# A change to a kernel

A Trainium2 kernel in Tile. Each change is traced through the code before it is run; then its result is given, and at the end why.

## The inputs

From the reference program:

~~~python
kernel_name = 'mk_sandwich_d2_jaxref_r8_7ec8b8'
~~~

The reference program's inputs, by name, type and shape:

~~~text
L0_attn_x: float32 [16, 256, 128]
L0_attn_in_proj_w: float32 [128, 512]
L0_attn_conv_w: float32 [256, 4]
L0_attn_conv_b: float32 [256]
L0_attn_x_proj_w: float32 [256, 40]
L0_attn_dt_proj_w: float32 [8, 256]
L0_attn_dt_proj_b: float32 [256]
L0_attn_A_log: float32 [256, 16]
L0_attn_D_param: float32 [256]
L0_attn_out_proj_w: float32 [256, 128]
L0_ffn_wq: float32 [128, 128]
L0_ffn_bq: float32 [128]
L0_ffn_wk: float32 [128, 128]
L0_ffn_bk: float32 [128]
L0_ffn_wv: float32 [128, 128]
L0_ffn_bv: float32 [128]
L0_ffn_wo: float32 [128, 128]
L0_ffn_bo: float32 [128]
L0_ffn_ln1_g: float32 [128]
L0_ffn_ln1_b: float32 [128]
L0_ffn_ln2_g: float32 [128]
L0_ffn_ln2_b: float32 [128]
L0_ffn_wr: float32 [128, 8]
L0_ffn_w1: float32 [8, 128, 512]
L0_ffn_b1: float32 [8, 512]
L0_ffn_w2: float32 [8, 512, 128]
L0_ffn_b2: float32 [8, 128]
L1_attn_W_qkv: float32 [128, 384]
L1_attn_b_qkv: float32 [384]
L1_attn_W_out: float32 [128, 128]
L1_attn_b_out: float32 [128]
L1_ffn_wqkv: float32 [2, 128, 1536]
L1_ffn_q_scale: float32 [2, 64]
L1_ffn_k_scale: float32 [2, 64]
L1_ffn_wo: float32 [2, 512, 128]
L1_ffn_ln_g: float32 [2, 128]
L1_ffn_ln_b: float32 [2, 128]
L1_ffn_w1: float32 [2, 128, 682]
L1_ffn_b1: float32 [2, 682]
L1_ffn_w2: float32 [2, 341, 128]
L1_ffn_b2: float32 [2, 128]
~~~

## The kernel

This version passes the check below. Parts that the changes do not touch are left out, as marked.

~~~python
from contextlib import ExitStack
import numpy as np
import concourse.bass as bass
import concourse.tile as tile
from concourse import mybir
from concourse._compat import with_exitstack
F32 = mybir.dt.float32
F32R = mybir.dt.float32r
BF16 = mybir.dt.bfloat16
I32 = mybir.dt.int32
AF = mybir.ActivationFunctionType
ALU = mybir.AluOpType
AX = mybir.AxisListType
PSUM = bass.MemoryType.PSUM
EPS = 1e-5
def host_constants():
    c = {}
    p = np.arange(128)
    sel8 = np.zeros((128, 8, 128), np.float32)
    for gi in range(8):
        for col in range(128):
            sel8[:, gi, col] = ((p % 64) // 8 == gi) & ((p % 8) == col // 16)
    c["c_sel8"] = sel8
    selT = np.zeros((128, 4, 32), np.float32)
    for j in range(4):
        selT[p, j, j * 8 + p // 16] = 1.0
    c["c_selT"] = selT
    c["c_ident"] = np.eye(128, dtype=np.float32)
    c["c_iota8"] = np.tile(np.arange(8, dtype=np.float32), (128, 1))
    sc0 = np.ones((128, 16, 5), np.float32)
    sc0[:, :, 0] = 0.0
    c["c_scan0"] = sc0
    c["c_off2"] = np.tile(np.array([[1, -1], [0, 1023]], np.float32), (128, 1, 1))
    sB = np.zeros((128, 2, 128), np.float32)
    for i in range(2):
        for col in range(128):
            sB[8 + 16 * i + col % 16, i, col] = sB[72 + 16 * i + col % 16, i, col] = 1.0
    c["c_selB"] = sB
    c["c_bd4"] = np.where((p[:, None] % 32) // 8 == np.arange(32)[None, :] // 8, 0.0, -1e30).astype(np.float32)
    o2 = np.zeros((128, 32), np.float32)
    o2[0:64, 0] = o2[64:128, 1] = 1.0
    c["c_ones2"] = o2
    c["c_zero"] = np.zeros((128, 256), np.float32)
    c["c_slot"] = (p[:, None] + 128 * np.arange(8)[None, :]).astype(np.float32)
    c["c_tri"] = np.triu(np.ones((128, 128), np.float32), 1)
    c["c_bd"] = (p[:, None] // 8 == np.arange(16)[None, :]).astype(np.float32)
    lm = np.full((128, 384), -1e30, np.float32)
    q, k = np.arange(128)[:, None], np.arange(256)[None, :]
    def ok(qi):
        win = qi // 64
        return (k <= qi) & (qi <= k + 64) & (k // 64 <= win) & (k // 64 >= win - 1)
# ... lines 52 to 54 left out
    c["c_lmask2"] = np.ascontiguousarray(lm2)
    f = np.float32
    half = np.arange(0, 64, 2, dtype=f)
    inv = (f(1.0) / np.power(f(10000.0), half / f(64))).astype(f)
    tt = np.arange(256, dtype=f)
    fr = tt[:, None] * inv[None, :]
    fr = np.concatenate([fr, fr], axis=-1)
    base = (half + f(0.4 * 64)) / f(1.4 * 64)
    sc = np.power(base[None, :], ((tt - f(128)) / f(32))[:, None])
    sc = np.concatenate([sc, sc], axis=-1)
    sg = np.where(np.arange(64) < 32, f(-1), f(1))[None, :]
    cos, sin = np.cos(fr), np.sin(fr) * sg
    rot = np.stack([cos * sc, sin * sc, cos / sc, sin / sc], axis=1).astype(f)
    rt = np.tile(rot.reshape(256, 2, 2, 64).transpose(3, 1, 2, 0), (2, 1, 1, 1))
    c["c_rotT"] = np.ascontiguousarray(rt)
# ... lines 70 to 77 left out
def sandwich_kernel(ctx, tc, t, stages=(1, 2, 3, 4, 5), NU=8):
    nc = tc.nc
    V, A, G, T, S = nc.vector, nc.scalar, nc.gpsimd, nc.tensor, nc.sync
    C = 1024
    per = ctx.enter_context(tc.tile_pool(name="per", bufs=1))
    dram = ctx.enter_context(tc.tile_pool(name="dram", bufs=1, space=bass.MemoryType.DRAM))
    def ldc(pool, name, shape, src, eng=None):
        x = pool.tile(shape, F32, tag=name, name=name)
        (eng or S).dma_start(x, src)
        return x
    def column(pool, name, src):
        return ldc(pool, name, [128, 1], src.rearrange("(p o) -> p o", o=1))
    A.preload_act_table_set("natural_log_exp_and_others")
    X = per.tile([128, 32, 128], F32, tag="X", name="X")
    xin = t["L0_attn_x"].rearrange("b (h p) d -> p (b h) d", p=128)
    for q in range(8):
        S.dma_start(X[:, 4 * q:4 * q + 4, :], xin[:, 4 * q:4 * q + 4, :])
    ident = ldc(per, "ident", [128, 128], t["c_ident"], A)
    LG = per.tile([128, 32, 8], F32, tag="LG", name="LG")
    IX = per.tile([128, 32, 2], F32, tag="IX", name="IX")
    LC = per.tile([128, 32, 2], F32, tag="LC", name="LC")
    MX = per.tile([128, 32, 2], F32, tag="MX", name="MX")
    iot = ldc(per, "iot", [128, 8], t["c_iota8"])
    cnt16 = per.tile([128, 16], F32, tag="cnt16", name="cnt16")
    V.memset(cnt16, 0.0)
    x2d = dram.tile([128, 32, 128], F32, tag="x2d", name="x2d")
    bufs = [dram.tile([8 * C, 128], F32, tag=f"buf{j}", name=f"buf{j}") for j in range(2)]
    ybuf = dram.tile([8 * C, 128], F32, tag="ybuf", name="ybuf")
    scat = []
    def rsqrt_eps(pool, var, n, tag, clip=False, shape=None):
        ve = pool.tile([128, n], F32, tag=tag + "ve", name=tag + "ve")
# ... lines 109 to 113 left out
        y = pool.tile([128, n], F32, tag=tag + "y", name=tag + "y")
        A.activation(y, ve, AF.Ln)
        A.activation(y, y, AF.Exp, scale=-0.5)
        q = pool.tile([128, n], F32, tag=tag + "q", name=tag + "q")
        V.tensor_tensor(q, y, y, ALU.mult)
        V.scalar_tensor_tensor(q, q, -0.5, ve, ALU.mult, ALU.mult)
        r = pool.tile([128, n], F32, tag=tag + "r", name=tag + "r")
        V.scalar_tensor_tensor(r, q, 1.5, y, ALU.add, ALU.mult)
        return r
    def row_stats(pool, srcs, tag):
        n = len(srcs)
        st = pool.tile([128, n, 6], F32, tag=tag + "st", name=tag + "st")
        mv = pool.tile([128, n, 2], F32, tag=tag + "mv", name=tag + "mv")
        for i, s in enumerate(srcs):
            V.bn_stats(st[:, i, :], s)
            V.bn_aggr(mv[:, i, :], st[:, i, :])
        return mv
    def scale_shift(pool, mv, r, n, tag):
        s = pool.tile([128, n], F32, tag=tag + "ss", name=tag + "ss")
        V.scalar_tensor_tensor(s, mv[:, :, 0], -1.0, r, ALU.mult, ALU.mult)
        return s
    def ln_coeffs(pool, srcs, tag):
        mv = row_stats(pool, srcs, tag)
        r = rsqrt_eps(pool, mv[:, :, 1], len(srcs), tag)
        return r, scale_shift(pool, mv, r, len(srcs), tag), mv
    def g_affine(out, in_, scale, shift):
        G.tensor_scalar(out, in_, scale, shift, ALU.mult, ALU.add)
    def transposes(dst, srcs):
        for i, s in enumerate(srcs):
            T.transpose(dst[:, 128 * i:128 * i + 128], s, ident)
    def pipeline(parts):
        steps = sorted(((a + (b - a) * i / n, k) for k, (a, b, n, _) in enumerate(parts) for i in range(n)))
        for _, k in steps:
            next(parts[k][3], None)
        for p in parts:
            assert next(p[3], "end") == "end"
    def phase1():
        with ExitStack() as pc:
            w = pc.enter_context(tc.tile_pool(name="mw", bufs=1))
            psg = pc.enter_context(tc.tile_pool(name="psg", bufs=2, space=PSUM))
            psy = pc.enter_context(tc.tile_pool(name="psy", bufs=1, space=PSUM))
            psm = pc.enter_context(tc.tile_pool(name="psm", bufs=1, space=PSUM))
            pss = pc.enter_context(tc.tile_pool(name="pss", bufs=2, space=PSUM))
            psa = pc.enter_context(tc.tile_pool(name="psa", bufs=2, space=PSUM))
            def ld(name, shape, src, eng=None):
                return ldc(w, name, shape, src, eng)
            def wt(name, shape, dt=F32):
                return w.tile(shape, dt, tag=name, name=name)
            setup = tc.tile_pool(name="mset", bufs=1)
# ... lines 163 to 178 left out
            wc = sp.tile([128, 4, 256], F32, tag="wc", name="wc")
            for k in range(4):
                V.tensor_tensor(wc[:, k, :], inw[:, 0:256], cwb[:, :, k], ALU.mult)
            def split(name, shape, src):
                hi, lo = wt(name + "h", shape, F32R), wt(name + "l", shape, F32R)
                A.copy(hi, src)
                V.tensor_tensor(lo, src, hi, ALU.subtract)
                return hi, lo
            wcs = split("wc", [128, 4, 256], wc)
            wzs = split("wz", [128, 256], inw[:, 256:512])
            dtws = split("dtw", [128, 256], dtw)
            selBf = ldc(sp, "selBf", [128, 2, 128], t["c_selB"])
            selB = wt("selB", [128, 2, 128], F32R)
            V.tensor_copy(selB, selBf)
            zf = ldc(sp, "zf", [128, 256], t["c_zero"])
            pjs = []
            for i in range(2):
                d = wt(f"pj{i}", [128, 512], F32R)
                for q in range(2):
                    V.tensor_copy(d[:, 256 * q:256 * q + 256], zf)
                pjs.append(d)
            pa = psm.tile([128, 512], F32, tag="m", name="pa")
            T.transpose(pa[:, 0:32], alog, ident[0:32, 0:32])
            aneg = wt("aneg", [128, 32])
            A.activation(aneg, pa[:, 0:32], AF.Exp)
            V.tensor_scalar(aneg, aneg, -1.0, None, ALU.mult)
            das = []
            for i in range(3):
                d = wt(f"da{i}", [128, 2, 256])
                G.memset(d, 0.0)
                das.append(d)
            xT, xL = (wt(nm, [128, 2, 259], F32R) for nm in ("xT", "xL"))
            for d in (xT, xL):
                V.tensor_copy(d[:, :, 0:3], zf[:, 0:6].rearrange("p (b t) -> p b t", b=2))
            aw = {nm: ld("aw" + nm, [128, 128], t["L0_ffn_w" + nm], A) for nm in "qkvo"}
            l1g, l1b = column(w, "l1g", t["L0_ffn_ln1_g"]), column(w, "l1b", t["L0_ffn_ln1_b"])
            l2g, l2b = column(w, "l2g", t["L0_ffn_ln2_g"]), column(w, "l2b", t["L0_ffn_ln2_b"])
            bcol = {nm: column(w, "ab" + nm, t["L0_ffn_b" + nm]) for nm in "qkv"}
            bo_bc = ld("bo_bc", [128, 128], t["L0_ffn_bo"].partition_broadcast(128))
            wr = ld("wr", [128, 8], t["L0_ffn_wr"])
            SC = 8 ** -0.5
            pb = psm.tile([128, 512], F32, tag="m", name="pb")
            for i, nm in enumerate("qkv"):
                T.matmul(pb[:, i:i + 1], aw[nm], l1b, start=True, stop=True)
            for i, nm in enumerate("qkv"):
                V.tensor_tensor(bcol[nm], bcol[nm], pb[:, i:i + 1], ALU.add)
            V.tensor_scalar(bcol["q"], bcol["q"], SC, None, ALU.mult)
            V.tensor_scalar(aw["q"], aw["q"], l1g, SC, ALU.mult, ALU.mult)
            V.tensor_scalar(aw["k"], aw["k"], l1g, None, ALU.mult)
            V.tensor_scalar(aw["v"], aw["v"], l1g, None, ALU.mult)
            onesf = wt("onesf", [128, 128])
            V.memset(onesf, 1.0)
            bvx, l2x = sp.tile([128, 128], F32, tag="bvx", name="bvx"), sp.tile([128, 128], F32, tag="l2x", name="l2x")
            V.tensor_scalar(bvx, onesf, bcol["v"], None, ALU.mult)
            V.tensor_scalar(l2x, onesf, l2b, None, ALU.mult)
            pb2 = psa.tile([128, 512], F32, tag="a", name="pb2")
            T.matmul(pb2[:, 0:128], bvx, aw["o"], start=True, stop=True)
            T.matmul(pb2[:, 128:136], l2x, wr, start=True, stop=True)
            V.tensor_tensor(bo_bc, bo_bc, pb2[:, 0:128], ALU.add)
            br_bc = wt("br_bc", [128, 8])
            V.tensor_copy(br_bc, pb2[:, 128:136])
            V.tensor_scalar(wr, wr, l2g, None, ALU.mult)
            Q4fs, K4fs = [], []
            for i in range(2):
                for lst, nm, val in ((Q4fs, "Q4f", 0.0), (K4fs, "K4f", 1.0)):
                    d = wt(f"{nm}{i}", [128, 4, 256])
                    G.memset(d, val)
                    lst.append(d)
            VXs = []
            for i in range(3):
                vx = wt(f"VX{i}", [128, 2, 16, 32])
                G.memset(vx, 0.0)
                G.memset(vx[:, :, :, 8:9], 1.0)
                VXs.append(vx)
            tri = ld("tri", [128, 128], t["c_tri"])
            sc0 = ld("sc0", [128, 16, 5], t["c_scan0"])
            off2 = ld("off2", [128, 2, 2], t["c_off2"])
            zt = wt("zt", [128, 1, 128])
            G.memset(zt, 0.0)
            for b in bufs:
                for q in range(8):
                    S.dma_start(b[C * q:C * q + C, :].rearrange("(p i) d -> p i d", p=128), zt.to_broadcast([128, 8, 128]))
            setup.__exit__(None, None, None)
            fk = pc.enter_context(tc.tile_pool(name="fk", bufs=2))
            ak = pc.enter_context(tc.tile_pool(name="ak", bufs=2))
            sm = pc.enter_context(tc.tile_pool(name="sm", bufs=2))
            nda = [0]
            def ft(name, shape=None, dt=F32, bufs=3):
                return fk.tile(shape or [128, 512], dt, tag="ftmp" if dt == F32 else "ftmpr", bufs=bufs, name=name)
            fronts = {}
            def front(u):
# ... lines 270 to 274 left out
                pT = psm.tile([128, 512], F32, tag="m", name="pT")
                transposes(pT, [xn[:, i, :] for i in range(4)])
                pTb = pT.rearrange("p (b t) -> p b t", b=2)
                A.copy(xT[:, :, 3:259], pTb)
                V.tensor_tensor(xL[:, :, 3:259], pTb, xT[:, :, 3:259], ALU.subtract)
                yield
                xz = fk.tile([128, 4, 512], F32, tag="xz", name="xz")
                for c in range(4):
                    px = psm.tile([128, 2, 256], F32, tag="m", name="px")
                    cs = slice(128 * (c % 2), 128 * (c % 2) + 128)
                    taps = [(wcs, k, slice(k, k + 256)) for k in range(4)] if c < 2 else [(wzs, None, slice(3, 259))]
                    mms = []
                    for (wh, wl), k, ts in taps:
                        wh, wl = (x[:, cs] if k is None else x[:, k, cs] for x in (wh, wl))
                        mms += [(wh, xT[:, :, ts]), (wh, xL[:, :, ts]), (wl, xT[:, :, ts])]
                    for n, (a, b) in enumerate(mms):
                        T.matmul(px, a, b, start=(n == 0), stop=(n == len(mms) - 1))
                    if c < 2:
                        A.activation(xz[:, c, :], px.rearrange("p b t -> p (b t)"), AF.Identity, bias=convb[:, c:c + 1])
                    else:
                        A.copy(xz[:, c, :], px.rearrange("p b t -> p (b t)"))
                    yield
                A.activation(xz, xz, AF.Silu)
                tc.keep_in_program_order(A.preload_act_table_set("natural_log_exp_and_others"))
                pd = psm.tile([128, 512], F32, tag="m", name="pd")
# ... lines 300 to 302 left out
                A.copy(pj[0:40], pd[0:40])
                V.tensor_tensor(pj[64:104], pd[0:40], pj[0:40], ALU.subtract)
                yield
                rep = []
                for i, nm in enumerate("BC"):
                    pb = psm.tile([128, 512], F32, tag="m", name="pb" + nm)
                    T.matmul(pb, selB[:, i, :], pj, start=True, stop=True)
                    rp = fk.tile([128, 512], F32, tag="rep" + nm, name="rep" + nm)
# ... lines 311 to 314 left out
                for dc in range(2):
                    pe = psm.tile([128, 512], F32, tag="m", name="pe")
# ... lines 317 to 323 left out
                    A.activation(e1, e1, AF.Ln, bias=1.0)
                    G.tensor_tensor(dt, dt, e1, ALU.add)
                    du = ft("du")
                    G.tensor_tensor(du, dt, xz[:, dc, :], ALU.mult)
                    for nm, src in (("t", dt), ("u", du)):
                        for h in range(2):
                            k = fk.tile([128, 512], F32R, tag=f"st{nm}{h}", bufs=2, name=f"st{nm}{h}")
                            r0 = slice(64 * h, 64 * h + 64)
                            A.copy(k[64 * h:64 * h + 64], src[r0])
                            if h == 0:
                                V.tensor_tensor(k[64:128], src[r0], k[0:64], ALU.subtract)
                            else:
                                V.tensor_tensor(k[0:64], src[r0], k[64:128], ALU.subtract)
                            stk[nm, dc, h] = k
                        yield
                fronts[u] = xz, rep, stk
            def loop(u):
                xz, rep, stk = fronts.pop(u)
                Xu = X[:, 4 * u:4 * u + 4, :]
                yg = fk.tile([128, 2, 512], F32, tag="yg", bufs=1, name="yg")
                for dc in range(2):
                    py = psy.tile([128, 512], F32, tag="y", name="py")
                    for j in range(4):
                        hcs = []
                        for ct in range(4):
                            gl = ct * 4 + j
                            g, half, gi = dc * 16 + gl, gl // 8, gl % 8
                            p1 = psg.tile([128, 2, 256], F32, tag="g", name="p1")
# ... lines 352 to 355 left out
                            p2 = psg.tile([128, 512], F32, tag="g", name="p2")
                            T.matmul(p2, sel8[:, gi, :], stk["u", dc, half], start=True, stop=True)
                            hh = fk.tile([128, 512], F32, tag="h", bufs=5, name="hh")
                            V.tensor_tensor(hh, p2, rep[0], ALU.mult)
                            V.tensor_tensor_scan(hh, da.rearrange("p b t -> p (b t)"), hh, 0.0, ALU.mult, ALU.add)
                            G.tensor_tensor(hh, hh, rep[1], ALU.mult)
                            hcs.append(hh)
                            yield
                        for ct in range(4):
# ... lines 365 to 367 left out
                po = psy.tile([128, 4, 128], F32, tag="y", name="po")
# ... lines 369 to 372 left out
                lno = fk.tile([128, 4, 128], F32, tag="h", bufs=5, name="lno")
                for i in range(4):
                    V.tensor_scalar(lno[:, i, :], po[:, i, :], mv[:, i, 0:1], r[:, i:i + 1], ALU.subtract, ALU.mult)
                G.tensor_tensor(Xu, Xu, lno, ALU.add)
            def at(name, shape=None, tag=None, dt=F32, bufs=2):
                return ak.tile(shape or [128, 256], dt, tag=tag or name, bufs=bufs, name=name)
            def pa(name, shape):
                return psa.tile(shape, F32, tag="a", name=name)
            heads = {}
            def attn_qkv(b):
                Q4f, K4f = Q4fs[b % 2], K4fs[b % 2]
                Xb = X[:, 2 * b:2 * b + 2, :]
                r, s, mv = ln_coeffs(sm, [Xb[:, i, :] for i in range(2)], "c")
                v2 = sm.tile([128, 2], F32, tag="v2", name="v2")
                V.tensor_tensor(v2, mv[:, :, 1], r, ALU.mult)
                V.tensor_tensor(v2, v2, r, ALU.mult)
                r1 = rsqrt_eps(sm, v2, 2, "d")
                rr = sm.tile([128, 2, 2], F32, tag="rr", name="rr")
                V.tensor_tensor(rr[:, 0, :], r, r1, ALU.mult)
                V.tensor_tensor(rr[:, 1, :], s, r1, ALU.mult)
                rs = sm.tile([128, 2, 2], F32, tag="rs1", bufs=5, name="rs1")
                V.tensor_copy(rs[:, 0, :], r)
                V.tensor_copy(rs[:, 1, :], s)
                hn = at("hn", [128, 2, 128], "atmp")
                for i in range(2):
                    A.activation(hn[:, i, :], Xb[:, i, :], AF.Identity, scale=rr[:, 0, i:i + 1], bias=rr[:, 1, i:i + 1])
                ph = pa("ph", [128, 256])
                transposes(ph, [hn[:, i, :] for i in range(2)])
                hT = at("hT", None, "atmp")
                A.copy(hT, ph)
                yield
                VX = VXs[b % 3]
                pq = pa("pq", [128, 2, 256])
                xq = at("xq", [128, 2, 256], "xq", bufs=1)
                for i, nm in enumerate("qk"):
                    T.matmul(pq[:, i, :], aw[nm], hT, start=True, stop=True)
                for i, nm in enumerate("qk"):
                    A.activation(xq[:, i, :], pq[:, i, :], AF.Identity, bias=bcol[nm])
                yield
                hi = at("hi", [128, 2, 256], "qhi", F32R, 1)
                lo = at("lo", [128, 2, 256], "qlo", F32R, 1)
                V.tensor_copy(hi, xq)
                V.tensor_tensor(lo, xq, hi, ALU.subtract)
                K4 = at("K4", [128, 4, 256], "K4", F32R, 3)
                Q4 = at("Q4", [128, 4, 256], "Q4", F32R)
                for i, (nm, f, d) in enumerate((("q", Q4f, Q4), ("k", K4f, K4))):
                    sd = dram.tile([16, 3, 8, 256], F32, tag="sd" + nm, bufs=2, name="sd" + nm)
                    for j, x in enumerate((hi, lo, hi) if i == 0 else (hi, hi, lo)):
                        S.dma_start(sd[:, j], x[:, i, :].bitcast(F32))
                    for r_ in range(4):
                        S.dma_start(f[32 * r_:32 * r_ + 24], sd.rearrange("(g r) j d t -> r (j d) g t", r=4)[r_])
                    G.tensor_scalar(d, f, 1.0, 0.0, ALU.mult, ALU.add)
                    yield
                pv = pa("pv", [128, 2, 128])
                for i in range(2):
                    T.matmul(pv[:, i, :], hT[:, 128 * i:128 * i + 128], aw["v"], start=True, stop=True)
                A.copy(VX[:, :, :, 0:8], pv.rearrange("p i (h d) -> p i h d", h=16))
                heads[b] = Q4, K4, rs
            def attn_max(b):
                Q4, K4, rs = heads[b]
                Q4f = Q4fs[b % 2]
                nmx = sm.tile([128, 2, 4, 4], F32, tag="nmx", name="nmx")
                for i in range(2):
                    for r_ in range(4):
                        for g in (0, 2):
                            pS = pss.tile([128, 2, 256], F32, tag="s", name="pS")
                            for k in range(2):
                                T.matmul(pS[:, k, :], Q4[32 * r_:32 * r_ + 24, g + k, 128 * i:128 * i + 128], K4[32 * r_:32 * r_ + 24, g + k, :], start=True, stop=True)
                            V.tensor_reduce(nmx[:, i, g:g + 2, r_], pS, AX.X, ALU.max, negate=True)
                            yield
                nm2 = sm.tile([128, 2, 16, 2], F32R, tag="nm2", name="nm2")
                nmf = nmx.rearrange("p i g r -> p i (g r)")
                V.tensor_copy(nm2[:, :, :, 0], nmf)
                V.tensor_tensor(nm2[:, :, :, 1], nmf, nm2[:, :, :, 0], ALU.subtract)
                pm = pa("pm", [32, 256])
                transposes(pm, [nm2[:, i].rearrange("p h j -> p (h j)").bitcast(F32) for i in range(2)])
                mT = at("mT", [32, 256], "atmp")
                A.copy(mT, pm)
                md = dram.tile([16, 2, 256], F32, tag="md", bufs=2, name="md")
                S.dma_start(md.rearrange("h j t -> (h j) t"), mT)
                for r_ in range(4):
                    S.dma_start(Q4f[32 * r_ + 24:32 * r_ + 26], md.rearrange("(g r) j t -> r j g t", r=4)[r_])
                Q4b = at("Q4b", [128, 4, 256], dt=F32R)
                G.tensor_scalar(Q4b, Q4f, 1.0, 0.0, ALU.mult, ALU.add)
                heads[b] = Q4b, K4, rs
            def attn_out(b, H2s):
                ho = 2 * (b % 2)
                if ho == 0:
                    H2s[b // 2] = ak.tile([128, 4, 128], F32, tag="H2", name="H2")
                H2 = H2s[b // 2]
                Q4b, K4, rs = heads.pop(b)
                VX = VXs[b % 3]
                ogs = [at("og", [128, 2, 256]) for _ in range(2)]
                for g in range(4):
                    po = pa("po", [128, 256])
                    es = []
                    for r_ in range(4):
                        pS = pss.tile([128, 2, 256], F32, tag="s", name="pST")
                        for kt in range(2):
                            T.matmul(pS[:, kt, :], K4[32 * r_:32 * r_ + 26, g, 128 * kt:128 * kt + 128], Q4b[32 * r_:32 * r_ + 26, g, :], start=True, stop=True)
                        e = ak.tile([128, 2, 256], F32, tag="E", bufs=5, name="E")
                        A.activation(e, pS, AF.Exp)
                        es.append(e)
                        yield
                    for kt in range(2):
                        for r_ in range(4):
                            T.matmul(po[32 * r_:32 * r_ + 32, :], VX[:, kt, 4 * g + r_, :], es[r_][:, kt, :], start=(kt == 0), stop=(kt == 1))
                    A.copy(ogs[g // 2][:, g % 2, :], po)
                    yield
                o = at("o", [128, 2, 16, 8], "otmp")
                for i in range(2):
                    pt = pa("pt", [128, 16, 32])
                    for g in range(4):
                        T.transpose(pt[:, 4 * g:4 * g + 4, :].rearrange("p r k -> p (r k)"), ogs[g // 2][:, g % 2, 128 * i:128 * i + 128], ident)
                    rc = sm.tile([128, 16], F32, tag="rc", name="rc")
                    V.reciprocal(rc, pt[:, :, 8])
                    V.tensor_tensor(o[:, i], pt[:, :, 0:8], rc[:, :, None].to_broadcast([128, 16, 8]), ALU.mult)
                pt2 = pa("pt2", [128, 256])
                transposes(pt2, [o[:, i].rearrange("p h d -> p (h d)") for i in range(2)])
                oT = at("oT", None, "otmp")
                A.copy(oT, pt2)
                yield
                xnb = at("xnb", [128, 2, 128], bufs=1)
                for i in range(2):
                    g_affine(xnb[:, i, :], X[:, 2 * b + i, :], rs[:, 0, i:i + 1], rs[:, 1, i:i + 1])
                G.tensor_tensor(xnb, xnb, bo_bc[:, None, :].to_broadcast([128, 2, 128]), ALU.add)
                pw = pa("pw", [128, 2, 128])
                for i in range(2):
                    T.matmul(pw[:, i, :], oT[:, 128 * i:128 * i + 128], aw["o"], start=True, stop=True)
                X2 = at("X2", [128, 2, 128], "otmp")
                V.tensor_tensor(X2, pw, xnb, ALU.add)
                S.dma_start(x2d[:, 2 * b:2 * b + 2, :], X2)
                yield
                r, s, _ = ln_coeffs(sm, [X2[:, i, :] for i in range(2)], "e")
                for i in range(2):
                    g_affine(H2[:, ho + i, :], X2[:, i, :], r[:, i:i + 1], s[:, i:i + 1])
                p3 = pa("p3", [128, 256])
                transposes(p3, [H2[:, ho + i, :] for i in range(2)])
                h2T = at("h2T", None, "otmp")
                A.copy(h2T, p3)
                pl = pa("pl", [128, 2, 8])
                for i in range(2):
                    T.matmul(pl[:, i, :], h2T[:, 128 * i:128 * i + 128], wr, start=True, stop=True)
                V.tensor_tensor(LG[:, 2 * b:2 * b + 2, :], pl, br_bc[:, None, :].to_broadcast([128, 2, 8]), ALU.add)
            def route(u, H2s):
                H2 = H2s.pop(u)
                us = slice(4 * u, 4 * u + 4)
                io = iot[:, None, :].to_broadcast([128, 4, 8])
                oh = sm.tile([128, 4, 2, 8], F32, tag="oh", name="oh")
                lg = LG[:, us, :]
                for j in range(2):
                    mx, ix = MX[:, us, j], IX[:, us, j]
                    V.tensor_reduce(mx, lg, AX.X, ALU.max)
                    q = sm.tile([128, 4, 8], F32, tag="rq", name="rq")
                    V.tensor_tensor(q, lg, mx[:, :, None].to_broadcast([128, 4, 8]), ALU.is_equal)
                    V.scalar_tensor_tensor(q, q, -8.0, io, ALU.mult, ALU.add)
                    V.tensor_reduce(ix, q, AX.X, ALU.min)
                    V.tensor_tensor(oh[:, :, j, :], q, ix[:, :, None].to_broadcast([128, 4, 8]), ALU.is_equal)
                    if j == 0:
                        lg = sm.tile([128, 4, 8], F32, tag="lg2", name="lg2")
                        V.scalar_tensor_tensor(lg, oh[:, :, 0, :], -3e38, LG[:, us, :], ALU.mult, ALU.add)
                ixs, lcs = IX[:, us, :], LC[:, us, :]
                V.tensor_scalar(ixs, ixs, 8.0, None, ALU.add)
                ohf = oh.rearrange("p i j e -> p (i j e)")
                pp = psa.tile([128, 2, 4, 16], F32, tag="a", name="pp")
                T.matmul(pp[:, 0].rearrange("p i e -> p (i e)"), tri, ohf, start=True, stop=True)
                T.matmul(pp[:, 1].rearrange("p i e -> p (i e)"), onesf, ohf, start=True, stop=True)
                arr = sm.tile([128, 16, 5], F32, tag="arr", name="arr")
                V.tensor_copy(arr[:, :, 0], cnt16)
                V.tensor_copy(arr[:, :, 1:5], pp[:, 1].rearrange("p i e -> p e i"))
                inc = sm.tile([128, 16, 5], F32, tag="inc", name="inc")
                V.tensor_tensor_scan(inc.rearrange("p e i -> p (e i)"), sc0.rearrange("p e i -> p (e i)"), arr.rearrange("p e i -> p (e i)"), 0.0, ALU.mult, ALU.add)
                V.tensor_copy(cnt16, inc[:, :, 4])
                loc = sm.tile([128, 4, 16], F32, tag="loc", name="loc")
                V.tensor_tensor(loc, pp[:, 0], inc[:, :, 0:4].rearrange("p e i -> p i e"), ALU.add)
                V.tensor_tensor(loc, loc, oh.rearrange("p i j e -> p i (j e)"), ALU.mult)
                V.tensor_reduce(lcs, loc.rearrange("p i (j e) -> p i j e", j=2), AX.X, ALU.add)
                v = sm.tile([128, 4, 2], F32, tag="rv", name="rv")
                V.tensor_scalar(v, lcs, float(C), -65536.0, ALU.is_lt, ALU.mult)
                sl = sm.tile([128, 4, 2], F32, tag="rs", name="rs")
                V.tensor_tensor(sl, lcs, off2[:, 0:1, :].to_broadcast([128, 4, 2]), ALU.mult)
                V.tensor_tensor(sl, sl, off2[:, 1:2, :].to_broadcast([128, 4, 2]), ALU.add)
                V.scalar_tensor_tensor(sl, ixs, float(C), sl, ALU.mult, ALU.add)
                si = sm.tile([128, 4, 2], I32, tag="si", bufs=3, name="si")
                V.scalar_tensor_tensor(si, v, 65536.0, sl, ALU.add, ALU.add)
                for i in range(4):
                    for j in range(2):
                        ins = G.indirect_dma_start(bufs[j][:], bass.IndirectOffsetOnAxis(ap=si[:, i, j:j + 1], axis=0), H2[:, i, :], None, bounds_check=8 * C - 1, oob_is_err=False)
                        for k in scat:
                            tc.declare_no_dep(ins.ins, k.ins, reason="distinct rows")
                        scat.append(ins)
                yield
            parts, H2 = [], {}
            AT = 3.01
            for u in range(NU):
                if 1 in stages:
                    parts.append((2 * u + -2, 2 * u + 0, 14, front(u)))
                    parts.append((2 * u, 2 * u + 2, 34, loop(u)))
                if 2 in stages:
                    for b in (2 * u, 2 * u + 1):
                        at_ = b + AT
                        parts.append((at_ + -1, at_ + -1 + 1, 5, attn_qkv(b)))
                        parts.append((at_ + 0, at_ + 0 + 1, 18, attn_max(b)))
                        parts.append((at_ + 1.5, at_ + 1.5 + 1.1, 25, attn_out(b, H2)))
                    parts.append((at_ + 1.5 + 1.2, at_ + 1.5 + 1.3, 2, route(u, H2)))
            pipeline(parts)
    def phase2():
        with ExitStack() as pc:
            w = pc.enter_context(tc.tile_pool(name="ew", bufs=1))
            wk = pc.enter_context(tc.tile_pool(name="ek", bufs=2))
            sm = pc.enter_context(tc.tile_pool(name="es", bufs=1))
            psm = pc.enter_context(tc.tile_pool(name="epsm", bufs=4, space=PSUM))
            psh = pc.enter_context(tc.tile_pool(name="epsh", bufs=4, space=PSUM))
            def s3(name, shape=None, dt=F32):
                return sm.tile(shape or [128, 32, 8], dt, tag=name, name=name)
            w1f = ldc(w, "w1f", [128, 8, 512], t["L0_ffn_w1"].rearrange("e c f -> c e f"), A)
            w2f = ldc(w, "w2f", [128, 8, 4, 128], t["L0_ffn_w2"].rearrange("e (k p) d -> p e k d", p=128), A)
            b1r = ldc(w, "b1r", [32, 128], t["L0_ffn_b1"].rearrange("e (k p) -> (e k) p", p=128))
            b2b = ldc(w, "b2b", [128, 8, 128], t["L0_ffn_b2"].rearrange("e d -> (e d)").partition_broadcast(128))
            g2c, b2c = column(w, "g2c", t["L0_ffn_ln2_g"]), column(w, "b2c", t["L0_ffn_ln2_b"])
            b1c = w.tile([128, 8, 4], F32, tag="b1c", name="b1c")
            sid = ldc(w, "sid", [128, 8], t["c_slot"])
            pb = psm.tile([128, 512], F32, tag="m", name="pb1")
            T.transpose(pb[:, 0:32], b1r, ident[0:32, 0:32])
            V.tensor_copy(b1c, pb[:, 0:32].rearrange("p (e k) -> p e k", e=8))
            pb2 = psm.tile([128, 512], F32, tag="m", name="pb2")
# ... lines 599 to 602 left out
            w1h = w.tile([128, 8, 512], F32R, tag="w1h", name="w1h")
            w1l = w.tile([128, 8, 512], F32R, tag="w1l", name="w1l")
            for e in range(8):
                V.tensor_scalar(w1h[:, e], w1f[:, e], g2c, None, ALU.mult)
                V.scalar_tensor_tensor(w1l[:, e], w1f[:, e], g2c, w1h[:, e], ALU.mult, ALU.subtract)
            n1 = cnt16[:, 0:8]
            m2 = s3("m2", [128, 8, 8])
            V.tensor_tensor(m2, sid[:, None, :].to_broadcast([128, 8, 8]), n1[:, :, None].to_broadcast([128, 8, 8]), ALU.is_ge)
            ybs = []
            for e in range(8):
                be = []
                for j in range(2):
                    b = wk.tile([128, 8, 128], F32, tag=f"be{j}", name=f"be{j}")
                    d = S.dma_start(b, bufs[j][C * e:C * e + C, :].rearrange("(i p) d -> p i d", p=128))
                    for k in scat:
                        tc.add_manual_dep(d.ins, k.ins.name, mybir.DependencyInfo(mybir.DependencyClass.Sync, mybir.DependencyReason.DATA), reason="rows are in place")
                    be.append(b)
                for i in range(8):
                    V.scalar_tensor_tensor(be[0][:, i, :], be[1][:, i, :], m2[:, e, i:i + 1], be[0][:, i, :], ALU.mult, ALU.add)
                ye = wk.tile([128, 8, 128], F32, tag="ye", name="ye")
                for hf in range(2):
                    pt = psm.tile([128, 512], F32, tag="m", name="pt")
                    transposes(pt, [be[0][:, 4 * hf + i, :] for i in range(4)])
                    xh = wk.tile([128, 512], F32R, tag="xh", name="xh")
                    xl = wk.tile([128, 512], F32R, tag="xl", name="xl")
                    A.copy(xh, pt)
                    V.tensor_tensor(xl, pt, xh, ALU.subtract)
                    hs = []
                    for k in range(4):
                        ph = psh.tile([128, 512], F32, tag="h", name="ph")
                        sl = slice(128 * k, 128 * k + 128)
                        T.matmul(ph, w1h[:, e, sl], xh, start=True, stop=False)
                        T.matmul(ph, w1h[:, e, sl], xl, start=False, stop=False)
                        T.matmul(ph, w1l[:, e, sl], xh, start=False, stop=True)
                        h = wk.tile([128, 512], F32, tag=f"hh{k}", name=f"hh{k}")
# ... lines 638 to 642 left out
                    py = psm.tile([128, 4, 128], F32, tag="m", name="py")
# ... lines 644 to 648 left out
            def bc8(x):
                return x[:, :, None].to_broadcast([128, 32, 8])
# ... lines 651 to 682 left out
            for u in range(NU):
                x2 = wk.tile([128, 4, 128], F32, tag="x2", name="x2")
                S.dma_start(x2, x2d[:, 4 * u:4 * u + 4, :])
                for i in range(4):
                    ti = 4 * u + i
                    for j, p in enumerate((p1, p2)):
                        y = wk.tile([128, 128], F32, tag="yy", bufs=8, name="yy")
# ... lines 690 to 696 left out
    def phase3():
        with ExitStack() as pc:
            w = pc.enter_context(tc.tile_pool(name="lw", bufs=1))
            psq = pc.enter_context(tc.tile_pool(name="lpq", bufs=2, space=PSUM))
            pss = pc.enter_context(tc.tile_pool(name="lps", bufs=3, space=PSUM))
            pso = pc.enter_context(tc.tile_pool(name="lpo", bufs=1, space=PSUM))
            psf = pc.enter_context(tc.tile_pool(name="lpf", bufs=2, space=PSUM))
            SC = 8 ** -0.5
            setup = tc.tile_pool(name="lset", bufs=1)
# ... lines 706 to 709 left out
            cwo = w.tile([128, 4, 4, 128], F32, tag="cwo", name="cwo")
# ... lines 711 to 721 left out
            selR = w.tile([16, 4, 128], F32R, tag="selR", name="selR")
            V.tensor_copy(selR, selRf)
            Ysh = []
            for i in range(2):
                d = w.tile([128, 4, 128], F32, tag=f"Ysh{i}", name=f"Ysh{i}")
                V.memset(d, 0.0)
                Ysh.append(d)
            ge = w.tile([128, 3, 512], F32, tag="ge", name="ge")
            V.memset(ge[:, 2, :], 0.0)
            def split(name, shape, src):
                hi = w.tile(shape, F32R, tag=name + "h", name=name + "h")
                lo = w.tile(shape, F32R, tag=name + "l", name=name + "l")
                A.copy(hi, src)
                V.tensor_tensor(lo, src, hi, ALU.subtract)
                return hi, lo
            L = []
            for l in range(2):
# ... lines 739 to 743 left out
                b1 = w.tile([128, 6], F32, tag=f"b1{l}", name=f"b1{l}")
                pb = psf.tile([128, 512], F32, tag="f", name="pb")
# ... lines 746 to 758 left out
                w2 = w.tile([128, 3, 128], F32, tag=f"w2{l}", name=f"w2{l}")
# ... lines 760 to 763 left out
                tabs = w.tile([128, 2, 2, 256], F32, tag=f"tab{l}", name=f"tab{l}")
                qs = sp.tile([128, 2, 2], F32, tag="qs", name="qs")
# ... lines 766 to 776 left out
            wk = pc.enter_context(tc.tile_pool(name="lk", bufs=1))
            sm = pc.enter_context(tc.tile_pool(name="ls", bufs=2))
            def sb(name, shape=None, tag=None, dt=F32, bufs=1):
                return wk.tile(shape or [128, 4, 128], dt, tag=tag or name, bufs=bufs, name=name)
            def st(name, shape, dt=F32):
                return sm.tile(shape, dt, tag=name, name=name)
            def pf(name, shape):
                return psf.tile(shape, F32, tag="f", name=name)
            def pq(name, shape):
                return psq.tile(shape, F32, tag="q", name=name)
            def norm4(dst, src, tag):
                r, s, _ = ln_coeffs(sm, [src[:, i, :] for i in range(4)], tag)
                for i in range(4):
                    g_affine(dst[:, i, :], src[:, i, :], r[:, i:i + 1], s[:, i:i + 1])
            Ys, QK, OT = {}, {}, {}
            def attn1(u):
# ... lines 793 to 857 left out
                yd = dram.tile([512, 128], F32, tag="yd", bufs=2, name="yd")
# ... lines 859 to 864 left out
            def begin(u):
                Y = Ys[u] = sb("Y", bufs=4)
                norm4(Y, X[:, 4 * u:4 * u + 4, :], "i")
                yield
            def finish(u):
                Y, Xu = Ys.pop(u), X[:, 4 * u:4 * u + 4, :]
                norm4(Y, Y, "j")
                G.tensor_tensor(Xu, Xu, Y, ALU.add)
                yield
            def shifted(ysh, Y):
                S.dma_start(ysh[:, :, 0:64], Y[:, :, 0:64])
                S.dma_start(ysh[1:128, :, 64:128], Y[0:127, :, 64:128])
                S.dma_start(ysh[0:1, 1::2, 64:128], Y[127:128, 0::2, 64:128])
            def hilo(src, n, pool, tag):
                pt = pool("pth", [128, 128 * n])
                transposes(pt, [src[:, i, :] for i in range(n)])
                hi, lo = (sb(x, [128, 128 * n], x + tag, F32R) for x in ("hi", "lo"))
                A.copy(hi, pt)
                V.tensor_tensor(lo, pt, hi, ALU.subtract)
                return hi, lo
            def mm3(out, lh, rh):
                T.matmul(out, lh[0], rh[0], start=True, stop=False)
                T.matmul(out, lh[0], rh[1], start=False, stop=False)
                T.matmul(out, lh[1], rh[0], start=False, stop=True)
# ... lines 889 to 896 left out
                def get(c):
                    pR = pf("pR", [128, 2, 256])
                    for k in range(2):
                        T.matmul(pR[:, k, :], selR[:, 2 * c + k, :], rT, start=True, stop=True)
                    return pR
                return get
            def qkv(b, l):
# ... lines 904 to 907 left out
                rq = sm.tile([128, 2, 8], F32, tag="rq", bufs=3, name="rq")
# ... lines 909 to 957 left out
            def inner(b, l):
# ... lines 959 to 963 left out
                for n in range(5):
                    if n < 4:
                        pp = [pss.tile([128, 2, 128], F32, tag="s", name="ps") for _ in range(2)]
# ... lines 967 to 973 left out
                        E = got[n] = sb("E", [128, 2, 2, 128], bufs=3)
# ... lines 975 to 978 left out
                    if n > 0:
                        c = n - 1
                        E = got.pop(c)
                        pt = pss.tile([128, 2, 2, 128], F32, tag="s", name="pte")
# ... lines 983 to 985 left out
                        if c % 2 == 0:
                            po = pso.tile([128, 2, 256], F32, tag="o", name="po")
# ... lines 988 to 1065 left out
_INS = [
# ... lines 1067 to 1074 left out
def kernel(**inputs):
    import concourse.bacc as bacc
    from concourse.bass_utils import run_bass_kernel_spmd
    nc = bacc.Bacc("TRN2", target_bir_lowering=False, num_devices=1)
    arrays = {n: np.ascontiguousarray(inputs[n]) for n in _INS}
    arrays.update(host_constants())
    aps = {n: nc.dram_tensor(n, a.shape, mybir.dt.from_np(a.dtype), kind="ExternalInput").ap() for n, a in arrays.items()}
    aps["out"] = nc.dram_tensor("out", (16, 256, 128), F32, kind="ExternalOutput").ap()
    with tile.TileContext(nc, schedule_with_timeline_sim=True) as tc:
        sandwich_kernel(tc, aps)
    r = run_bass_kernel_spmd(nc, [arrays], core_ids=[0])
    return r.results[0]["out"]
~~~

## The check

Each version is built for the chip and then run in the instruction-level simulator with its race detector on. The run must end, and the outputs must be finite and agree with the reference within bounds. A version can fail by a data race, a semaphore race, a deadlock, NaN or inf, wrong values, a read of memory that it has not written, or a refusal by the build. The simulator fills memory that was never written with NaN and refuses most reads of bytes that still belong to an earlier tile. Tile gives a tile its slot at its first write; tiles of one tag take their slots in the order in which the code first writes them, while other ready work may be reordered; a deadlock over slots is found when the kernel is built.

## Change 1, to the kernel above

~~~diff
--- before.py
+++ after.py
@@ -40,6 +40,7 @@
     o2 = np.zeros((128, 32), np.float32)
     o2[0:64, 0] = o2[64:128, 1] = 1.0
     c["c_ones2"] = o2
+    c["c_e2"] = (np.arange(32)[:, None] // 2 == np.arange(16)[None, :]).astype(np.float32)
     c["c_zero"] = np.zeros((128, 256), np.float32)
     c["c_slot"] = (p[:, None] + 128 * np.arange(8)[None, :]).astype(np.float32)
     c["c_tri"] = np.triu(np.ones((128, 128), np.float32), 1)
@@ -238,12 +239,13 @@
             br_bc = wt("br_bc", [128, 8])
             V.tensor_copy(br_bc, pb2[:, 128:136])
             V.tensor_scalar(wr, wr, l2g, None, ALU.mult)
-            Q4fs, K4fs = [], []
-            for i in range(2):
-                for lst, nm, val in ((Q4fs, "Q4f", 0.0), (K4fs, "K4f", 1.0)):
-                    d = wt(f"{nm}{i}", [128, 4, 256])
-                    G.memset(d, val)
-                    lst.append(d)
+            Qzs, K4s = [], []
+            for i in range(5):
+                d = wt(f"QK{i}", [128, 4, 4, 256] if i < 2 else [128, 4, 256])
+                G.memset(d, 0.0)
+                (Qzs if i < 2 else K4s).append(d)
+            e2 = wt("e2", [32, 16], F32R)
+            V.tensor_copy(e2, ldc(sp, "e2f", [32, 16], t["c_e2"]))
             VXs = []
             for i in range(3):
                 vx = wt(f"VX{i}", [128, 2, 16, 32])
@@ -380,7 +382,7 @@
                 return psa.tile(shape, F32, tag="a", name=name)
             heads = {}
             def attn_qkv(b):
-                Q4f, K4f = Q4fs[b % 2], K4fs[b % 2]
+                Qz, K4 = Qzs[b % 2], K4s[b % 3]
                 Xb = X[:, 2 * b:2 * b + 2, :]
                 r, s, mv = ln_coeffs(sm, [Xb[:, i, :] for i in range(2)], "c")
                 v2 = sm.tile([128, 2], F32, tag="v2", name="v2")
@@ -403,41 +405,37 @@
                 yield
                 VX = VXs[b % 3]
                 pq = pa("pq", [128, 2, 256])
-                xq = at("xq", [128, 2, 256], "xq", bufs=1)
                 for i, nm in enumerate("qk"):
                     T.matmul(pq[:, i, :], aw[nm], hT, start=True, stop=True)
-                for i, nm in enumerate("qk"):
-                    A.activation(xq[:, i, :], pq[:, i, :], AF.Identity, bias=bcol[nm])
-                yield
                 hi = at("hi", [128, 2, 256], "qhi", F32R, 1)
                 lo = at("lo", [128, 2, 256], "qlo", F32R, 1)
-                V.tensor_copy(hi, xq)
-                V.tensor_tensor(lo, xq, hi, ALU.subtract)
-                K4 = at("K4", [128, 4, 256], "K4", F32R, 3)
-                Q4 = at("Q4", [128, 4, 256], "Q4", F32R)
-                for i, (nm, f, d) in enumerate((("q", Q4f, Q4), ("k", K4f, K4))):
+                for i, nm in enumerate("qk"):
+                    A.activation(hi[:, i, :], pq[:, i, :], AF.Identity, bias=bcol[nm])
+                for i, nm in enumerate("qk"):
+                    V.scalar_tensor_tensor(lo[:, i, :], pq[:, i, :], bcol[nm], hi[:, i, :], ALU.add, ALU.subtract)
+                yield
+                for i, nm in enumerate("qk"):
                     sd = dram.tile([16, 3, 8, 256], F32, tag="sd" + nm, bufs=2, name="sd" + nm)
                     for j, x in enumerate((hi, lo, hi) if i == 0 else (hi, hi, lo)):
                         S.dma_start(sd[:, j], x[:, i, :].bitcast(F32))
                     for r_ in range(4):
-                        S.dma_start(f[32 * r_:32 * r_ + 24], sd.rearrange("(g r) j d t -> r (j d) g t", r=4)[r_])
-                    G.tensor_scalar(d, f, 1.0, 0.0, ALU.mult, ALU.add)
+                        rows = slice(32 * r_, 32 * r_ + 24)
+                        S.dma_start(Qz[rows, r_] if i == 0 else K4[rows], sd.rearrange("(g r) j d t -> r (j d) g t", r=4)[r_])
                     yield
                 pv = pa("pv", [128, 2, 128])
                 for i in range(2):
                     T.matmul(pv[:, i, :], hT[:, 128 * i:128 * i + 128], aw["v"], start=True, stop=True)
                 A.copy(VX[:, :, :, 0:8], pv.rearrange("p i (h d) -> p i h d", h=16))
-                heads[b] = Q4, K4, rs
+                heads[b] = Qz.bitcast(F32R), K4.bitcast(F32R), rs
             def attn_max(b):
-                Q4, K4, rs = heads[b]
-                Q4f = Q4fs[b % 2]
+                Qz, K4, rs = heads[b]
                 nmx = sm.tile([128, 2, 4, 4], F32, tag="nmx", name="nmx")
                 for i in range(2):
                     for r_ in range(4):
                         for g in (0, 2):
                             pS = pss.tile([128, 2, 256], F32, tag="s", name="pS")
                             for k in range(2):
-                                T.matmul(pS[:, k, :], Q4[32 * r_:32 * r_ + 24, g + k, 128 * i:128 * i + 128], K4[32 * r_:32 * r_ + 24, g + k, :], start=True, stop=True)
+                                T.matmul(pS[:, k, :], Qz[:, r_, g + k, 128 * i:128 * i + 128], K4[:, g + k, :], start=True, stop=True)
                             V.tensor_reduce(nmx[:, i, g:g + 2, r_], pS, AX.X, ALU.max, negate=True)
                             yield
                 nm2 = sm.tile([128, 2, 16, 2], F32R, tag="nm2", name="nm2")
@@ -446,21 +444,15 @@
                 V.tensor_tensor(nm2[:, :, :, 1], nmf, nm2[:, :, :, 0], ALU.subtract)
                 pm = pa("pm", [32, 256])
                 transposes(pm, [nm2[:, i].rearrange("p h j -> p (h j)").bitcast(F32) for i in range(2)])
-                mT = at("mT", [32, 256], "atmp")
+                mT = at("mT", [32, 256], "mT", F32R)
                 A.copy(mT, pm)
-                md = dram.tile([16, 2, 256], F32, tag="md", bufs=2, name="md")
-                S.dma_start(md.rearrange("h j t -> (h j) t"), mT)
-                for r_ in range(4):
-                    S.dma_start(Q4f[32 * r_ + 24:32 * r_ + 26], md.rearrange("(g r) j t -> r j g t", r=4)[r_])
-                Q4b = at("Q4b", [128, 4, 256], dt=F32R)
-                G.tensor_scalar(Q4b, Q4f, 1.0, 0.0, ALU.mult, ALU.add)
-                heads[b] = Q4b, K4, rs
+                heads[b] = Qz, K4, rs, mT
             def attn_out(b, H2s):
                 ho = 2 * (b % 2)
                 if ho == 0:
                     H2s[b // 2] = ak.tile([128, 4, 128], F32, tag="H2", name="H2")
                 H2 = H2s[b // 2]
-                Q4b, K4, rs = heads.pop(b)
+                Qz, K4, rs, mT = heads.pop(b)
                 VX = VXs[b % 3]
                 ogs = [at("og", [128, 2, 256]) for _ in range(2)]
                 for g in range(4):
@@ -469,7 +461,9 @@
                     for r_ in range(4):
                         pS = pss.tile([128, 2, 256], F32, tag="s", name="pST")
                         for kt in range(2):
-                            T.matmul(pS[:, kt, :], K4[32 * r_:32 * r_ + 26, g, 128 * kt:128 * kt + 128], Q4b[32 * r_:32 * r_ + 26, g, :], start=True, stop=True)
+                            T.matmul(pS[:, kt, :], K4[:, g, 128 * kt:128 * kt + 128], Qz[:, r_, g, :], start=True, stop=False)
+                            h = 4 * g + r_
+                            T.matmul(pS[:, kt, :], e2[:, h:h + 1].to_broadcast([32, 128]), mT, start=False, stop=True)
                         e = ak.tile([128, 2, 256], F32, tag="E", bufs=5, name="E")
                         A.activation(e, pS, AF.Exp)
                         es.append(e)
~~~

### Trace

1. The hunks, in order.
 - `host_constants`: adds `c_e2`, a [32,16] array with 1 where `p // 2 == h`.
 - Setup: the four [128,4,256] tiles Q4f/K4f give way to `QK0`, `QK1` at [128,4,4,256] (Qzs), `QK2`..`QK4` at [128,4,256] (K4s), and `e2` in F32R with its staging tile `e2f` in the setup pool.
 - `attn_qkv` head: picks `Qzs[b % 2]` and `K4s[b % 3]`.
 - `attn_qkv` body: `xq` is gone, and hi/lo are computed straight from PSUM `pq`. Pool tags K4 (3 slots) and Q4 (2 slots) and their two G copies are gone. DMAs write Qz/K4 directly, and F32R bitcasts go into `heads`.
 - `attn_max`: full-height matmuls from Qz and K4.
 - `attn_max` tail: `mT` gets its own F32R tag; the DRAM round trip through `md` and the `Q4b` tile are removed.
 - `attn_out`: pops four items, and the score matmul becomes a K=128 product plus a K=32 product with `e2`.

2. Space. Removed per partition: 4·4096 (Q4f/K4f) + 2048 (xq) + 3·4096 (K4) + 2·4096 (Q4) + 2·4096 (Q4b) = 47104 bytes. Added: 2·16384 + 3·4096 + 64 + 2·1024 (mT) = 47168 bytes. Net growth is 64 bytes before padding. The total cannot be formed, because `loop`, `front` and setup lines are left out. During setup the weight pool is 28 KiB larger, but fk, ak and sm are not open then. Nothing here points to a failure.

3. Layout of Qz. `sd` holds [h, j, d, t] with h = 4g + r. The DMA for `r_` delivers (j d)=24 rows, g=4, t=256, and the target `Qz[rows, r_]` is [24,4,256]. The shapes agree. Rows outside 32r..32r+23 of slice r stay at the memset's 0.0. K4 rows 24..31 of each quadrant are 0.0 too. Summing over 128 partitions therefore leaves exactly head 4g+r's 24 rows. No NaN enters, since every byte is memset first.

4. The max term. `nm2` is [128, i, h, j], flattened to row 2h+j, and its transpose puts 32 rows in `pm`. Column `h` of `e2` is 1 on rows 2h and 2h+1, so the second matmul adds hi + lo of the negated max for head h = 4g+r_, the same for each key row. That is what rows 24 and 25 of the old K4f (value 1.0) did. `mT` has two slots in a tag of its own: mT(b) is written near b+3.95 and last read near b+5.30, while mT(b+2) comes near b+5.95. This closes on the slot count.

5. New operands. `e2[:, h:h+1].to_broadcast([32, 128])` is a stationary operand with a zero column step on 32 partitions. Its partitions come from dim 0 alone, as required. `pS` is 2·256 fp32 = 2048 bytes, one bank. Does `start=True` for kt=1 harm kt=0? The bits of the whole bank are cleared, but kt=0's group was already closed by its second matmul. The Trainium skill's PSUM page says that only bits are cleared, not data, so kt=0's sums stay. `scalar_tensor_tensor` for lo has one PSUM tensor, an SBUF pointer scalar and an SBUF tensor, within the limit of one PSUM tensor input.

6. F32 tiles bitcast to F32R. The bytes in Qz and K4 are those of `hi`/`lo`, rounded by their F32R outputs, or zero. The values are therefore legitimate F32R. Whether the builder insists on an F32R-typed producer for such an operand is not shown by any printed line. The removed `G.tensor_scalar(d, f, 1.0, 0.0, ...)` copies and `V.tensor_copy(selB, selBf)` fit such a rule, but do not prove it. This stays as a residual build risk.

7. Lifetimes of the fixed buffers. The removed copies also decoupled Q from its staging tile: `attn_out(b)` used to read `Q4b`, a pool tile, whereas now it reads `Qzs[b % 2]` itself. Fixed tiles have no slot rotation, so a read sees whatever the latest write in program order left. Which comes first in program order, `attn_qkv(b+2)`'s write or `attn_out(b)`'s read?

8. Program order comes from `pipeline`, where segment i of a part runs at a + (b−a)·i/n. For batch b, `at_ = b + 3.01`.
 - `attn_qkv(b)`: from b+2.01, step 0.2, n=5. The new body has yields after hT, after hi/lo, after q and after k, then the tail: five segments. The Q DMAs are segment 2, at b+2.41, and the K DMAs are segment 3, at b+2.61.
 - `attn_max(b)`: from b+3.01 with 16 yields, the tail at b+3.01+16/18 = b+3.90.
 - `attn_out(b)`: from b+4.51, step 1.1/25 = 0.044. Score matmuls occupy segments 0 to 18, that is b+4.51 to b+5.30.
 - `attn_qkv(b+2)`: Q DMAs at (b+2)+2.41 = b+4.41.

9. By hand for b=0. Q(0) goes into Qz0 at 2.41, and attn_max(0) reads it from 3.01 to 3.9. At 4.41 `attn_qkv(2)` takes `Qzs[0]` and DMAs Q(2) over all 24-row blocks of all four r slices. At 4.51 `attn_out(0)` issues its first matmul on `Qz[:, 0, 0, :]`, which now holds Q(2). For b=7, Qz1 gets Q(9) at 11.41 and is read for batch 7 from 11.51. For b=13, Q(15) lands at 17.41 and the read starts at 17.51. Only batches 14 and 15 keep their own Q, since no batch 16 or 17 exists. The tracked dependency makes the later-traced matmul wait for the DMA, so the wrong order is enforced rather than raced.

10. Does K suffer likewise? `K4s[b % 3]` is rewritten by `attn_qkv(b+3)` at b+5.61. The last read is at b+5.30. Three buffers suffice. VX, also `b % 3`, is rewritten in segment 4 at b+5.81, after its last matmul (segment 19, b+5.35).

11. Before the change the overwrite at b+4.41 hit only Q4f, already copied into `Q4b` at b+3.90, and Q4b(b+2) is written at b+5.90. That explains why the two-deep staging was correct then.

12. Consequence. For batches 0 to 13 the exponent is K(b)·Q(b+2) minus the max of Q(b). The row sum comes from the ones column of VX, so the softmax is still normalised wherever that sum is not 0, and stays finite there unless a score exceeds its borrowed max by about 88, which LN-scaled inputs make unlikely. The attention output belongs to another batch's queries, and it feeds X2, the logits and the top-2 routing.

13. Weighing. The overwrite of Qz is certain on every schedule, as it is fixed in program order. Neither a race nor a slot deadlock arises, because the tiles are fixed and every dependency points backwards in the trace. A build refusal over the bitcast operands would come first, but rests on nothing printed. The forecast is finite wrong values.

Verdict before the run: it gives wrong values (chance of passing: 4 in 100).

### Result

The version produced NaN or inf.

~~~text
NonfiniteError: dt.float32@pST_1901_set:[[512, 128], [1, 512]]_acted has 626 nonfinite elements, 0.9552001953125%
~~~

## Trying a fix

Steps 7 to 9 found it: `Qzs[b % 2]` holds Q(b+2) when `attn_out(b)` reads it. Step 12 misjudged the effect: `A.activation(e, pS, AF.Exp)` on `pST` overflows under the foreign max, giving 626 nonfinite among 128·512 elements, 0.955 percent.

~~~diff
--- before.py
+++ after.py
@@ -568,5 +568,5 @@
                         parts.append((at_ + -1, at_ + -1 + 1, 5, attn_qkv(b)))
                         parts.append((at_ + 0, at_ + 0 + 1, 18, attn_max(b)))
-                        parts.append((at_ + 1.5, at_ + 1.5 + 1.1, 25, attn_out(b, H2)))
+                        parts.append((at_ + 0.9, at_ + 0.9 + 0.6, 25, attn_out(b, H2)))
                     parts.append((at_ + 1.5 + 1.2, at_ + 1.5 + 1.3, 2, route(u, H2)))
             pipeline(parts)
~~~

Score reads of `attn_out(b)` now run from b+3.91, after the `mT` tail at b+3.90, to b+4.342, before Q(b+2) lands at b+4.41. No space is added, whereas a third Qz would take 16384 bytes per partition. Successive `attn_out` parts stay apart, ending near b+4.44 against b+4.91, so E, og, otmp and H2 slots keep their order. A hidden precision or race fault remains possible, but less likely than a pass. Chance of passing: 84 in 100.

The patched version passed the check.

The run confirms that reading `Qz` before `attn_qkv(b+2)` rewrites it removes the fault; the patched version was not run on a chip. The patch cures the fault by moving `attn_out(b)` earlier in program order and keeps the whole change. It gives up the program-order overlap of `attn_out(b)` with `attn_max(b+2)`, and leaves b+4.342 against b+4.41 as a narrow margin for any later edit of these windows.

## Why change 1 failed

A fixed tile holds whatever the latest write in program order left, and tracked dependencies enforce that order, even a wrong one; this comes from the code and Tile's semantics. With a max from other data, "score minus own max is at most 0" is lost. A chip would compute the same mismatched scores, so it is harmed too (not run).

The trace in hindsight. Step 12 went wrong, and step 13 took its forecast of finite wrong values from it, after steps 7 to 9 had reached the real cause. Step 12 held that the softmax stays finite unless a score exceeds "its borrowed max by about 88, which LN-scaled inputs make unlikely". Nothing was computed for this. LN scales `hn`, but the scores also pass through `aw["q"]` and `aw["k"]`, whose magnitudes were not checked.

The printed code shows that the max subtraction is the guard before an unclamped `AF.Exp`, and that 16·16·256·256 scores per run, about 16.8 million, pass through that exp. In batches 0 to 13, which hold about 14.7 million of them, the max came from another batch's Q than the scores. One overflow is enough to stop the check. The weights' scale is not printed, but the guard's loss made NaN or inf the first thing to weigh.

Step 4 places `mT` near b+3.95 and b+5.95. By step 8 these are b+3.90 and b+5.90, and its conclusion stands. The bitcast risk of step 6 did not materialise: the patched version keeps the bitcasts, and it builds and passes.

To carry over. When a change removes a copy out of a fixed, index-rotated buffer, compare the next writer's position in program order with the last reader's. If the overwritten operand feeds an exp whose max came from the old data, weigh overflow before wrong values.
